# A change to a kernel

A Trainium2 kernel in raw Bass. Each change is traced through the code before it is run; then its result is given, and at the end why.

## The inputs

The reference program's inputs, by name, type and shape:

~~~text
x: float32 [4, 512, 512]
ctx_512: float32 [4, 512, 128]
mask_SxS2_bk1: bool [512, 512]
mask_BxS2_bf0: bool [4, 512]
L0_xattn_Wq: float32 [128, 128]
L0_xattn_bq: float32 [128]
L0_xattn_Wk: float32 [128, 128]
L0_xattn_bk: float32 [128]
L0_ffn_router_w: float32 [512, 8]
L0_ffn_gate_up_w: float32 [8, 512, 512]
L0_ffn_down_w: float32 [8, 256, 512]
L0_ffn_shared_gate_w: float32 [512, 256]
L0_ffn_shared_up_w: float32 [512, 256]
L0_ffn_shared_down_w: float32 [256, 512]
~~~

## The kernel

This version passes the check below. Parts that the changes do not touch are left out, as marked.

~~~python
import numpy as np
import concourse.bass as bass
from concourse import mybir
from contextlib import ExitStack
P = 128
B, S, D, H = 4, 512, 512, 128
T = B * S
TILES = T // P
RT = S // P
KC = D // P
E, K, I = 8, 2, 256
IC = I // P
SHARED = 0
CH = 2
ROUTED = (K * T + E * (P - 1)) // P
JOBS = TILES + ROUTED
EPS = 1e-5
SCALING = float(H) ** -0.5
BIG = 3e38
MASKED = -1e30
SCRATCH = 2048
XS = 4
X2S = 6
TS = 3
LAG = 2
AHEAD = 2
ROW = D + E
CHUNKS = 3 * (E + 1)
EARLY = 3 * (E - 1)
NC = K * TILES
def build(nc, x, ctx, mask, kpad, wq, bq, wk, bk, router_w, gate_up_w, down_w, sg_w, su_w, sd_w, out):
    f32r = mybir.dt.float32r
    f32, bf16, i32, u8 = mybir.dt.float32, mybir.dt.bfloat16, mybir.dt.int32, mybir.dt.uint8
    ALU, ACT, X = mybir.AluOpType, mybir.ActivationFunctionType, mybir.AxisListType.X
# ... lines 35 to 39 left out
    with stack:
        def sem(name):
            return stack.enter_context(nc.semaphore(name))
        def sems(name, n=XS):
            return [sem(f"{name}{i}") for i in range(n)]
        top_of = [(nc.sbuf_base + 31) // 32 * 32]
        size = {f32: 4, f32r: 4, bf16: 2, i32: 4, u8: 1}
        def at(offset, name, shape, dt=f32):
            return nc.alloc_sbuf_tensor_at(name, shape, dt, offset=offset, align_bytes=32)
        def new(name, shape, dt=f32):
            offset = top_of[0]
            top_of[0] = (offset + int(np.prod(shape[1:])) * size[dt] + 31) // 32 * 32
            assert top_of[0] <= nc.sbuf_usable_end
            return at(offset, name, shape, dt)
# ... lines 54 to 63 left out
        ctx_in = at(gu_hi_at + 6 * 8192, "ctx_in", [P, TILES, H])
        qkT = at(gu_hi_at + 7 * 8192, "qkT", [P, 2 * T])
        ctxT = at(dn_hi_at + 6 * 4096, "ctxT", [P, 2, S])
        mask_pen = at(dn_hi_at + 7 * 4096, "mask_pen", [P, RT, S], bf16)
        kpad_pen = at(dn_hi_at + 8 * 4096, "kpad_pen", [P, B, S], bf16)
        mask_in = at(gu_lo_at + 6 * 4096, "mask_in", [P, RT, S], u8)
        kpad_in = at(gu_lo_at + 6 * 4096 + 2048, "kpad_in", [P, B, S], u8)
        xn = at(gu_lo_at + 7 * 4096, "xn", [P, XS, D])
        wqk = at(dn_lo_at + 6 * 2048, "wqk", [P, 2, H])
        wqkT = at(dn_lo_at + 6 * 2048 + 1024, "wqkT", [P, 2, H])
        pen = at(dn_lo_at + 7 * 2048, "pen", [P, XS, S], bf16)
# ... lines 75 to 90 left out
        y = at(x2_at, "y", [P, XS, D])
        xg = at(xin_at, "xg", [P, XS, ROW])
        arena = [x2_at + XS * D * 4]
        def old(name, shape, dt=f32):
            offset = arena[0]
            arena[0] = (offset + int(np.prod(shape[1:])) * size[dt] + 31) // 32 * 32
            assert arena[0] <= xin_at + XS * D * 4
            return at(offset, name, shape, dt)
        oh = old("oh", [P, K, TILES * E])
        eq_at = arena[0]
# ... lines 101 to 107 stand in the diff
        ecmp = old("ecmp", [P, ROUTED, E], bf16)
        G = old("G", [P, NC, ROUTED], bf16)
        R = old("R", [P, NC, 2, ROUTED], bf16)
        OB = [at(x_hi_at + 2048, "OB0", [P, NC // 4, P], bf16), at(x_lo_at + 2048, "OB1", [P, NC // 4, P], bf16)]
        ident = new("ident", [P, P])
        ones = new("ones", [P, P], bf16)
        triangle = new("triangle", [P, P], bf16)
        iotap = new("iotap", [P, P], bf16)
# ... lines 116 to 122 stand in the diff
        jexpert = new("jexpert", [P, ROUTED], i32)
        jgather = new("jgather", [P, ROUTED], i32)
# ... lines 125 to 142 stand in the diff
        rw_hi = new("rw_hi", [P, KC, E], f32r)
        rw_lo = new("rw_lo", [P, KC, E], bf16)
        bqk = new("bqk", [P, 2])
        mhalf = new("mhalf", [P, 2])
        bn = new("bn", [P, XS, 2, 6])
        mv = new("mv", [P, XS, 2, 2])
        ve = new("ve", [P, XS, 2])
        rstd = new("rstd", [P, XS, 2])
        nmr = new("nmr", [P, XS])
        rowmax = new("rowmax", [P, XS])
# ... lines 153 to 156 left out
        zeros = at(x2_at + (X2S - 1) * D * 4, "zeros", [P, D])
        qT = qkT[:, 0:T]
        kT = qkT[:, T:2 * T]
        bank = [stack.enter_context(nc.psum_tensor(f"bank{i}", [P, 512], f32)) for i in range(8)]
# ... lines 161 to 166 left out
        ps_logit = bank[7][:, 0:TILES * E]
        ps_rank = bank[7][:, TILES * E:(2 * TILES + 1) * E]
        ps_map = bank[7][:, (2 * TILES + 1) * E:(2 * TILES + 1) * E + 2 * ROUTED]
# ... lines 170 to 176 left out
        ld_w, ld_b, ld_ctx0, ld_ctx, ld_mask, ld_rw = (
            sem("ld_w"), sem("ld_b"), sem("ld_ctx0"), sem("ld_ctx"), sem("ld_mask"), sem("ld_rw"))
        ld_x, ld_st, st_xn, st_y = sems("ld_x"), sems("ld_st", 3), sems("st_xn"), sems("st_y", X2S)
        gt_xg, add_y = sems("gt_xg"), sems("add_y")
        st_trash, st_p8 = sem("st_trash"), sem("st_p8")
        c_ident, c_half, c_table, zero_s = sem("c_ident"), sem("c_half"), sem("c_table"), sem("zero_s")
        hi_s, lo_s, rwhi_s, rwlo_s = sem("hi_s"), sem("lo_s"), sem("rwhi_s"), sem("rwlo_s")
        bq_ready, wT_ps, wT_ready, ctxT_ps, ctxT_ready, proj_ps, proj_ready = (
            sem("bq_ready"), sem("wT_ps"), sem("wT_ready"), sem("ctxT_ps"), sem("ctxT_ready"), sem("proj_ps"),
            sem("proj_ready"))
        pen_ready, pen_s = sem("pen_ready"), sem("pen_s")
        score_ps, raw_s, max_s, nbias_s, exp_s, rinv_s, x2_s = (
            sem("score_ps"), sem("raw_s"), sem("max_s"), sem("nbias_s"), sem("exp_s"), sem("rinv_s"), sem("x2_s"))
        bn1_s, bn2_s, mv1_s, mv2_s, ve_s, rstd_s, nmr_s, xn_s = (
            sem("bn1_s"), sem("bn2_s"), sem("mv1_s"), sem("mv2_s"), sem("ve_s"), sem("rstd_s"), sem("nmr_s"), sem("xn_s"))
        xT_ps, xhi_s, xbf_s, xlo_s, logit_ps = (
            sem("xT_ps"), sem("xhi_s"), sem("xbf_s"), sem("xlo_s"), sem("logit_ps"))
# ... lines 194 to 202 stand in the diff
        dn_src = down_w.rearrange("e (k p) d -> e p k d", p=P)
        def third(pair, c):
# ... lines 205 to 211 stand in the diff
            return 16 * (t // X2S + 1)
        @block.sync
        def _(sp):
            ctx_rows = ctx.rearrange("b (r p) h -> p (b r) h", p=P)
            sp.dma_start(wqk[:, 0, :], wq).then_inc(ld_w, 16)
            sp.dma_start(wqk[:, 1, :], wk).then_inc(ld_w, 16)
            sp.dma_start(ctx_in[:, 0:RT], ctx_rows[:, 0:RT]).then_inc(ld_ctx0, 16)
            sp.dma_start(xin[:, 0, :], x_t[0]).then_inc(ld_x[0], 16)
            sp.dma_start(ctx_in[:, RT:], ctx_rows[:, RT:]).then_inc(ld_ctx, 16)
            for t in range(1, AHEAD):
# ... lines 222 to 229 left out
            def weights(c):
                expert, i = c // 3 - 1, c % 3
                sp.wait_ge(lo_s, c - 2)
# ... lines 233 to 240 left out
            def y_store(t):
                sp.wait_ge(y_s, t + 1)
                sp.dma_start(out_t[t], x2[:, t % X2S, :]).then_inc(st_y[t % X2S], 16)
            for s in range(TILES):
                for c in chunks(s)[0:1]:
                    weights(c + 3)
                if s + XS < TILES:
                    x_load(s + XS)
                if s - LAG - 1 >= 0:
                    y_store(s - LAG - 1)
# ... lines 251 to 262 stand in the diff
            steps = [0]
            def then(ins):
                steps[0] += 1
                ins.then_inc(pool_step, 1)
                pool.wait_ge(pool_step, steps[0])
            g = nc.gpsimd
            def iota(dst, pattern, base_, mult):
                return g.iota(dst, pattern=pattern, base=base_, channel_multiplier=mult,
                              allow_small_or_imprecise_dtypes=True)
            then(g.memset(ident[:], 0.0))
# ... lines 273 to 276 left out
            def inv_std(r, first, end, number):
                g.tensor_scalar(ve[:, r, first:end], mv[:, r, first:end, 1], EPS, None, ALU.add).then_inc(ve_s, 1)
# ... lines 279 to 283 left out
            def pair_inv_std(s):
# ... lines 285 to 289 left out
                g.tensor_scalar(nmr[:, s % XS:s % XS + 1], mv[:, s % XS, 0, 0:1], rstd[:, s % XS, 0:1], -1.0,
                                ALU.mult, ALU.mult).then_inc(nmr_s, 1)
            def penalty(t):
                if t >= XS:
                    pool.wait_ge(max_s, t - XS + 1)
                g.tensor_tensor(pen[:, t % XS, :], mask_pen[:, t % RT, :], kpad_pen[:, t // RT, :],
                                ALU.add).then_inc(pen_s, 1)
            def low_part(c):
                pool.wait_ge(hi_s, c + 1)
                g.tensor_tensor(third((gu_lo, dn_lo), c), stage[:, c % 3], third((gu_hi, dn_hi), c).bitcast(f32),
                                ALU.subtract).then_inc(lo_s, 1)
# ... lines 301 to 307 left out
            g.dma_start(out_t[TILES:TILES + XS].rearrange("r p d -> p r d"),
                        zeros[:].unsqueeze(1).to_broadcast([P, XS, D])).then_inc(st_trash, 16)
            for s in range(TILES):
                if s + 2 < TILES:
                    penalty(s + 2)
                for c in chunks(s)[0:1]:
                    low_part(c)
                pair_inv_std(s)
                for c in chunks(s)[1:]:
                    low_part(c)
                if s == 4:
                    iota(idx8[:], [[-1, E]], E, 0)
                    iota(k128[:], [[P, TILES]], 0, 0)
# ... lines 321 to 327 stand in the diff
                    iota(pidx[:], [[0, (ROUTED + 1) // XS], [P, XS]], T + 1, 1)
                    for i in range(4):
                        g.memset(ntile[i][:], 0.0)
                if s == 7:
                    g.memset(ones[:], 1.0)
                    then(g.memset(triangle[:], 1.0))
                    g.affine_select(out=triangle[:], in_=triangle[:], compare_op=ALU.is_gt, fill=0.0, base=0,
                                    pattern=[[1, P]], channel_multiplier=-1).then_inc(c_table, 1)
            def late_low(c):
                place, i = c // 3, c % 3
                if i < 2:
                    t = TILES - XS + 2 * (place - 7) + i
                    pool.wait_ge(st_xn[t % XS], stored_xn(t))
                    pool.wait_ge(xT_ps, t + 1)
# ... lines 342 to 354 stand in the diff
                if n < TILES + XS:
                    pool.wait_ge(table_s, 1)
                else:
                    pool.wait_ge(h_s, n - XS + 1)
                g.indirect_dma_start(
                    out=xg[:, r, :], out_offset=None, in_=xn_dram,
                    in_offset=bass.IndirectOffsetOnAxis(ap=jgather[:, n - TILES:n - TILES + 1], axis=0),
                    bounds_check=T - 1).then_inc(gt_xg[r], 16)
            def needed(n, d):
                return pool.value_load(jneed[0:1, d - 1, n - TILES:n - TILES + 1], min_val=16,
                                       max_val=16 * (ROUTED // XS + 1))
            def scatter(n):
                r, turn = n % XS, (n - TILES) // XS
                first = n < TILES + 2 * XS - 1
                need = [] if first else [needed(n, d) for d in range(1, XS)]
                pool.wait_ge(y_s, n + 1)
                for d in range(1, XS):
                    if not first:
                        pool.wait_ge(add_y[(n - d) % XS], need[d - 1])
                    elif n - d >= TILES:
                        pool.wait_ge(add_y[(n - d) % XS], 16 * ((n - d - TILES) // XS + 1))
                g.indirect_dma_start(
                    out=out, out_offset=bass.IndirectOffsetOnAxis(ap=jscatter[:, n - TILES:n - TILES + 1], axis=0),
                    in_=y[:, r, :], in_offset=None, bounds_check=T + XS * P - 1, compute_op=ALU.add).then_inc(add_y[r], 16)
            for t in range(TILES - XS, TILES):
                pool.wait_ge(st_xn[t % XS], stored_xn(t))
# ... lines 381 to 393 stand in the diff
        def _(act):
            a = nc.scalar
            act.dma_start(bqk[:, 0:1], bq.rearrange("(p o) -> p o", o=1)).then_inc(ld_b, 16)
            act.dma_start(bqk[:, 1:2], bk.rearrange("(p o) -> p o", o=1)).then_inc(ld_b, 16)
            act.dma_start(mask_in[:], mask.rearrange("(r p) s -> p r s", p=P)).then_inc(ld_mask, 16)
            act.dma_start(kpad_in[:].rearrange("p b s -> p (b s)"),
                          kpad.rearrange("b s -> (b s)").partition_broadcast(P)).then_inc(ld_mask, 16)
            act.dma_start(rw[:], router_w.rearrange("(k p) e -> p k e", p=P)).then_inc(ld_rw, 16)
            def ctx_copy(b):
# ... lines 403 to 406 left out
            def projections(b):
                for w, dst in enumerate((qT, kT)):
                    act.wait_ge(proj_ps, 2 * b + w + 1)
                    a.activation(dst[:, b * S:(b + 1) * S], ps_proj[w][:], ACT.Identity, bias=bqk[:, w:w + 1],
                                 scale=SCALING if w == 0 else 1.0).then_inc(proj_ready, 1)
            def expo(s):
                act.wait_ge(nbias_s, s + 1)
                a.activation(ps_score[s % 2][:], ps_score[s % 2][:], ACT.Exp, bias=nbias[:, s % XS:s % XS + 1],
                             scale=rstd[:, (s - AHEAD) % XS, 1:2], accum_out=rowsum[:, s % XS:s % XS + 1]).then_inc(exp_s, 1)
# ... lines 416 to 418 left out
            def half_tanh(n):
# ... lines 420 to 422 left out
                a.activation(h[:, n % 2, :], ps_g(n)[:, 0:I], ACT.Tanh, scale=0.5).then_inc(act_s, 1)
            def x_high(n):
                act.wait_ge(xT_ps, n + 1)
                if n >= TS:
                    act.wait_ge(g_ps, n - TS + 1)
                    act.wait_ge(logit_ps, min(n - TS + 1, TILES))
                a.copy(x_hi[:, n % TS], rows_T(n)).then_inc(xhi_s, 1)
                a.copy(x_bf[:, n % TS], rows_T(n)).then_inc(xbf_s, 1)
            def h_high(n):
                act.wait_ge(hT_ps, n + 1)
                if n >= 2:
                    act.wait_ge(y_ps, n - 1)
# ... lines 435 to 440 stand in the diff
                    act.wait_ge(st_xn[s % XS], stored_xn(s - XS))
                    act.wait_ge(xT_ps, s - XS + 1)
                a.activation(xn[:, s % XS, :], x2[:, s % X2S, :], ACT.Identity, bias=nmr[:, s % XS:s % XS + 1],
                             scale=rstd[:, s % XS, 0:1]).then_inc(xn_s, 1)
            act.wait_ge(wT_ps, 1)
            a.copy(wqkT[:].rearrange("p w o -> p (w o)"), ps_wT[:, 0:2 * H]).then_inc(wT_ready, 1)
            ctx_copy(0)
            act.wait_ge(ld_b, 32)
            a.mul(bqk[:, 0:1], bqk[:, 0:1], SCALING).then_inc(bq_ready, 1)
# ... lines 450 to 454 left out
            for s in range(TILES):
                j = s - LAG
                expo(s)
                if s + 1 < B:
                    projections(s + 1)
                if s + 2 < B:
                    ctx_copy(s + 2)
                if j >= 0:
                    half_tanh(j)
                for c in chunks(s):
                    high_part(c)
                if s >= 1:
# ... lines 467 to 472 stand in the diff
                    act.wait_ge(score_ps, TILES)
                else:
                    act.wait_ge(pen_s, TILES)
                high_part(c)
# ... lines 477 to 491 stand in the diff
            a.copy(amap[:].rearrange("p a j -> p (a j)"), ps_map).then_inc(map_s, 1)
            def silu(n):
                act.wait_ge(g_ps, n + 1)
                act.wait_ge(hT_ps, n - 1)
# ... lines 496 to 503 stand in the diff
                silu(n)
                if n + 1 < JOBS:
                    x_high(n + 1)
            h_high(JOBS - 1)
        @block.vector
        def _(dve):
            v = nc.vector
            def x_stats(t):
                r = (t - AHEAD) % XS
# ... lines 513 to 518 left out
            def x2_stats(t):
                dve.wait_ge(x2_s, t + 1)
                v.bn_stats(bn[:, t % XS, 0, :], x2[:, t % X2S, :]).then_inc(bn2_s, 1)
            def x2_mean(t):
                dve.wait_ge(bn2_s, t + 1)
                v.bn_aggr(mv[:, t % XS, 0, :], bn[:, t % XS, 0, :]).then_inc(mv2_s, 1)
            def raw_scores(t):
                dve.wait_ge(score_ps, t + 1)
                dve.wait_ge(mv1_s, t + 1)
                v.scalar_tensor_tensor(ps_score[t % 2][:], xin[:, t % XS, :], mv[:, (t - AHEAD) % XS, 1, 0:1],
                                       ps_score[t % 2][:], ALU.subtract, ALU.mult).then_inc(raw_s, 1)
            def mask_and_max(t):
                dve.wait_ge(raw_s, t + 1)
                dve.wait_ge(pen_s, t + 1)
                v.tensor_tensor_reduce(out=ps_score[t % 2][:], in0=ps_score[t % 2][:], in1=pen[:, t % XS, :], scale=1.0,
                                       scalar=MASKED / 2, op0=ALU.add, op1=ALU.max,
                                       accum_out=rowmax[:, t % XS:t % XS + 1]).then_inc(max_s, 1)
            def neg_max(t):
                dve.wait_ge(max_s, t + 1)
                dve.wait_ge(rstd_s, t + 1)
                v.tensor_scalar(nbias[:, t % XS:t % XS + 1], rowmax[:, t % XS:t % XS + 1],
                                rstd[:, (t - AHEAD) % XS, 1:2], -1.0, ALU.mult, ALU.mult).then_inc(nbias_s, 1)
            def inv_sum(t):
                dve.wait_ge(exp_s, t + 1)
                v.reciprocal(rinv[:, t % XS:t % XS + 1], rowsum[:, t % XS:t % XS + 1]).then_inc(rinv_s, 1)
            def residual(t):
# ... lines 545 to 549 left out
                v.scalar_tensor_tensor(x2[:, t % X2S, :], ps_score[t % 2][:], rinv[:, t % XS:t % XS + 1],
                                       xin[:, t % XS, :], ALU.mult, ALU.add).then_inc(x2_s, 1)
            def x_low(n):
                dve.wait_ge(xbf_s, n + 1)
                if n >= TS:
                    dve.wait_ge(g_ps, n - TS + 1)
                    dve.wait_ge(logit_ps, min(n - TS + 1, TILES))
                v.tensor_tensor(x_lo[:, n % TS], rows_T(n), x_hi[:, n % TS].bitcast(f32), ALU.subtract).then_inc(xlo_s, 1)
            def h_low(n):
                dve.wait_ge(hbf_s, n + 1)
                if n >= 2:
                    dve.wait_ge(y_ps, n - 1)
                v.tensor_tensor(h_lo[:, n % 2], ps_hT[:, 0:I].rearrange("p (c t) -> p c t", c=IC),
                                h_hi[:, n % 2].bitcast(f32), ALU.subtract).then_inc(hlo_s, 1)
            def gated_shared(n):
                dve.wait_ge(act_s, n + 1)
                v.scalar_tensor_tensor(h[:, n % 2, :], h[:, n % 2, :], 1.0, ps_g(n)[:, 0:I], ALU.add,
                                       ALU.mult).then_inc(sm_s, 1)
                dve.wait_ge(sm_s, n + 1)
                v.scalar_tensor_tensor(h[:, n % 2, :], ps_g(n)[:, I:2 * I], 0.5, h[:, n % 2, :], ALU.mult,
                                       ALU.mult).then_inc(h_s, 1)
            def y_shared(n):
                dve.wait_ge(y_ps, n + 1)
                dve.wait_ge(xn_s, n + 1)
                v.tensor_tensor(x2[:, n % X2S, :], ps_y(n)[:], x2[:, n % X2S, :], ALU.add).then_inc(y_s, 1)
            dve.wait_ge(ld_mask, 32)
            v.tensor_scalar(mask_pen[:], mask_in[:], MASKED, None, ALU.mult).then_inc(pen_ready, 1)
            x_stats(0)
            x_mean(0)
            v.tensor_scalar(kpad_pen[:], kpad_in[:], MASKED, None, ALU.mult).then_inc(pen_ready, 1)
# ... lines 580 to 583 left out
            for s in range(TILES):
                j = s - LAG
                raw_scores(s)
                mask_and_max(s)
                neg_max(s)
                if s + AHEAD < TILES:
                    x_stats(s + AHEAD)
                if j >= 1:
                    h_low(j - 1)
                if s + AHEAD < TILES:
# ... lines 594 to 605 stand in the diff
            def then(ins):
                steps[0] += 1
                ins.then_inc(dve_step, 1)
                dve.wait_ge(dve_step, steps[0])
            def wide(column, shape):
                return column.unsqueeze(2).to_broadcast(shape)
            def choose():
                dve.wait_ge(c_table, 1)
                dve.wait_ge(logit_ps, TILES)
                for t in (TILES - X2S, TILES - X2S + 1):
                    dve.wait_ge(st_y[t % X2S], stored_y(t))
                v.memset(ohs[:, 0:E], 0.0)
                v.memset(ohs[:, (TILES + 1) * E:], 0.0)
                lg = ps_logit.rearrange("p (t e) -> p t e", e=E)
                ids = idx8[:].unsqueeze(1).to_broadcast([P, TILES, E])
                src = lg
                for k in range(K):
                    chosen = oh[:, k].rearrange("p (t e) -> p t e", e=E)
                    then(v.tensor_reduce(top[:, k], src, X, ALU.max))
                    then(v.tensor_tensor(eq[:], src, wide(top[:, k], [P, TILES, E]), ALU.is_equal))
                    then(v.tensor_tensor(eq[:], eq[:], ids, ALU.mult))
                    then(v.tensor_reduce(best[:], eq[:], X, ALU.max))
                    then(v.tensor_tensor(chosen, ids, wide(best[:], [P, TILES, E]), ALU.is_equal))
                    if k == 0:
# ... lines 630 to 644 stand in the diff
                then(v.tensor_reduce(ntile[0][:, 4:], cmp[:], X, ALU.add))
                for i, d in enumerate((1, 2, 4)):
                    then(v.tensor_tensor(ntile[i + 1][:, 4:], ntile[i][:, 4:], ntile[i][:, 4 - d:4 - d + E], ALU.add))
                then(v.tensor_tensor(base[:], ntile[3][:, 4:], ntile[0][:, 4:], ALU.subtract))
                then(v.scalar_tensor_tensor(place[:], base[:].unsqueeze(1).to_broadcast([P, TILES, E]), float(P),
                                            ps_rank[:, 0:TILES * E].rearrange("p (t e) -> p t e", e=E), ALU.mult, ALU.add))
            def place_of_choice():
                then(v.tensor_tensor(both2[:], oh[:], place[:].rearrange("p t e -> p (t e)").unsqueeze(1).to_broadcast(
                    [P, K, TILES * E]), ALU.mult))
                with nc.allow_low_precision("whole numbers"):
# ... lines 655 to 660 stand in the diff
                dve.wait_ge(G_s, 1)
                v.tensor_scalar(R[:, :, 0, :], G[:], tok1[:], None, ALU.mult).then_inc(R1_s, 1)
            def row_of_choice(part):
# ... lines 664 to 707 stand in the diff
                v.scalar_tensor_tensor(h[:, n % 2, :], ps_g(n)[:, I:2 * I], xg[:, n % XS, bass.ds(e + (D - 1), 1)],
                                       h[:, n % 2, :], ALU.mult, ALU.mult).then_inc(h_s, 1)
            def y_routed(n):
                dve.wait_ge(y_ps, n + 1)
                if n < TILES + XS:
                    dve.wait_ge(st_y[n % XS], 16 * ((TILES - 1 - n % XS) // X2S + 1))
                else:
                    dve.wait_ge(add_y[n % XS], 16 * ((n - TILES) // XS))
                v.tensor_copy(y[:, n % XS, :], ps_y(n)[:]).then_inc(y_s, 1)
            x_low(TILES)
            for n in range(TILES, JOBS):
                if n > TILES:
                    h_low(n - 1)
# ... lines 721 to 725 left out
            h_low(JOBS - 1)
            y_routed(JOBS - 1)
        @block.tensor
        def _(pe):
            tn = nc.tensor
            def ctx_transpose(b):
# ... lines 732 to 734 left out
                for r in range(RT):
                    last = tn.transpose(ps_ctxT[:, r * P:(r + 1) * P], ctx_in[:, b * RT + r, :], ident[:])
                last.then_inc(ctxT_ps, 1)
# ... lines 738 to 750 left out
                          stop=True).then_inc(score_ps, 1)
            def xn_transpose(t):
                pe.wait_ge(xn_s, t + 1)
                if t:
                    pe.wait_ge(xbf_s, t)
                    pe.wait_ge(xlo_s, t)
                for k in range(KC):
                    last = tn.transpose(ps_xT[0][:, k * P:(k + 1) * P], xn[:, t % XS, k * P:(k + 1) * P], ident[:])
                last.then_inc(xT_ps, 1)
# ... lines 760 to 765 stand in the diff
                for k in range(KC):
                    tn.matmul(dst, x_bf[:, t % TS, k, :], rw_lo[:, k, :], start=(k == 0), stop=False)
                for k in range(KC):
                    tn.matmul(dst, x_lo[:, t % TS, k, :], rw_hi[:, k, :], start=False, stop=False)
                for k in range(KC):
                    last = tn.matmul(dst, x_hi[:, t % TS, k, :], rw_hi[:, k, :], start=False, stop=(k == KC - 1))
                last.then_inc(logit_ps, 1)
            def gate_up_high(n, e):
                pe.wait_ge(xhi_s, n + 1)
# ... lines 775 to 780 left out
            def gate_up_low(n, e):
# ... lines 782 to 785 left out
                for k in range(KC):
                    last = tn.matmul(ps_g(n)[:], x_lo[:, n % TS, k, :], gu_hi[:, e, k, :], start=False, stop=(k == KC - 1))
                last.then_inc(g_ps, 1)
            def h_transpose(n):
                pe.wait_ge(h_s, n + 1)
                if n:
                    pe.wait_ge(hlo_s, n)
                    pe.wait_ge(hbf_s, n)
                for c in range(IC):
                    last = tn.transpose(ps_hT[:, c * P:(c + 1) * P], h[:, n % 2, c * P:(c + 1) * P], ident[:])
                last.then_inc(hT_ps, 1)
            def down(n, e):
                pe.wait_ge(hhi_s, n + 1)
                if n > TILES + 1:
                    pe.wait_ge(y_s, n - 1)
                elif n:
                    pe.wait_ge(y_s, min(n, TILES))
                for c in range(IC):
                    tn.matmul(ps_y(n)[:], h_hi[:, n % 2, c, :], dn_hi[:, e, c, :], start=(c == 0), stop=False)
                pe.wait_ge(hbf_s, n + 1)
                for c in range(IC):
                    tn.matmul(ps_y(n)[:], h_bf[:, n % 2, c, :], dn_lo[:, e, c, :], start=False, stop=False)
                pe.wait_ge(hlo_s, n + 1)
                for c in range(IC):
                    last = tn.matmul(ps_y(n)[:], h_lo[:, n % 2, c, :], dn_hi[:, e, c, :], start=False, stop=(c == IC - 1))
                last.then_inc(y_ps, 1)
            def ranks():
                pe.wait_ge(ohs_s, 1)
                pe.wait_ge(c_table, 1)
                tn.matmul(ps_rank, ones[:], ohs[:, 0:(TILES + 1) * E], start=True, stop=False)
                for d in range(2, TILES + 1):
                    tn.matmul(ps_rank[:, d * E:], ones[:], ohs[:, E:(TILES + 2 - d) * E], start=False, stop=False)
                last = tn.matmul(ps_rank, triangle[:], ohs[:, E:], start=False, stop=True)
                last.then_inc(rank_ps, 1)
            def job_rows(part):
                n = NC // 4
                pe.wait_ge(OB_s, part + 1)
                for i in range(part * n, (part + 1) * n):
                    last = tn.matmul(ps_map, OB[part % 2][:, i - part * n, :], R[:, i].rearrange("p m j -> p (m j)"),
                                     start=(i == 0), stop=(i == NC - 1))
                last.then_inc(map_ps, 1)
            pe.wait_ge(c_ident, 1)
            pe.wait_ge(ld_w, 32)
            for w in range(2):
                last = tn.transpose(ps_wT[:, w * H:(w + 1) * H], wqk[:, w, :], ident[:])
            last.then_inc(wT_ps, 1)
# ... lines 832 to 835 left out
            for s in range(TILES):
# ... lines 837 to 841 left out
                if j == 0:
                    pe.wait_ge(lo_s, 3)
                if j >= 0:
                    gate_up_high(j, SHARED)
                    gate_up_low(j, SHARED)
                if j >= 1:
                    down(j - 1, SHARED)
                if s >= 1:
                    xn_transpose(s - 1)
                if s + 1 < TILES:
                    scores(s + 1)
                if j >= 0:
                    h_transpose(j)
                    logits(j)
            gate_up_high(TILES - 2, SHARED)
            gate_up_low(TILES - 2, SHARED)
# ... lines 858 to 875 stand in the diff
                    pe.wait_ge(xbf_s, n - 1)
                    pe.wait_ge(xlo_s, n - 1)
                elif n == TILES:
                    pe.wait_ge(xbf_s, TILES)
                    pe.wait_ge(xlo_s, TILES)
                for k in range(KC):
                    last = tn.transpose(ps_xT[n % 2][:, k * P:(k + 1) * P], xg[:, n % XS, k * P:(k + 1) * P], ident[:])
# ... lines 883 to 892 stand in the diff
                gate_up_low(n, e)
                if n + 1 < JOBS:
                    x_transpose(n + 1)
                if n > TILES:
                    down(n - 1, before)
                before = e
            h_transpose(JOBS - 1)
            down(JOBS - 1, before)
_INS = ['x', 'ctx_512', 'mask_SxS2_bk1', 'mask_BxS2_bf0', 'L0_xattn_Wq', 'L0_xattn_bq', 'L0_xattn_Wk',
# ... lines 902 to 916 left out
~~~

## The check

Each version is built for the chip and then run in the instruction-level simulator with its race detector on. The run must end, and the outputs must be finite and agree with the reference within bounds. A version can fail by a data race, a semaphore race, a deadlock, NaN or inf, wrong values, a read of memory that it has not written, or a refusal by the build. The simulator fills memory that was never written with NaN and refuses most reads of bytes that still belong to an earlier tile.

## Change 1, to the kernel above

~~~diff
--- before.py
+++ after.py
@@ -101,7 +101,11 @@
         eq = old("eq", [P, TILES, E])
         lg2 = old("lg2", [P, TILES, E])
         both = at(eq_at, "both", [P, K, TILES * E])
+        both2_at = arena[0]
         both2 = old("both2", [P, K, TILES * E])
+        amap = at(both2_at, "amap", [P, 2, ROUTED])
+        tok = at(both2_at + 320, "tok", [P, ROUTED])
+        hole = at(both2_at + 480, "hole", [P, ROUTED])
         place = old("place", [P, TILES, E])
         other = at(arena[0], "other", [P, XS - 1, ROUTED])
         cmp = old("cmp", [P, E, TILES])
@@ -116,7 +120,7 @@
         idx8 = new("idx8", [P, E])
         k128 = new("k128", [P, TILES])
         jcol = new("jcol", [P, ROUTED])
-        t128 = new("t128", [P, K, TILES])
+        jlow = new("jlow", [P, XS], i32)
         tok1 = new("tok1", [P, 1])
         pidx = new("pidx", [P, ROUTED + 1])
         turns16 = new("turns16", [P, ROUTED + 1])
@@ -125,18 +129,15 @@
         jscatter = new("jscatter", [P, ROUTED], i32)
         jneed = new("jneed", [P, XS - 1, ROUTED], i32)
         efl = new("efl", [P, ROUTED])
-        amap = new("amap", [P, 2, ROUTED])
-        tok = new("tok", [P, ROUTED])
-        hole = new("hole", [P, ROUTED])
         ohs = at(x_bf_at + 1024, "ohs", [P, (TILES + 2) * E], bf16)
         p8 = at(x_bf_at + 1024 + 288, "p8", [P, TILES, E])
         top = new("top", [P, K, TILES])
         best = new("best", [P, TILES])
-        pexp = new("pexp", [P, K, TILES])
-        prob = new("prob", [P, K, TILES])
+        pexp = new("pexp", [P, TILES, E])
         slot = new("slot", [P, NC], i32)
         job = new("job", [P, NC], i32)
         row = new("row", [P, NC], i32)
+        rowf = new("rowf", [P, NC])
         ntile = [new(f"ntile{i}", [P, 4 + E]) for i in range(4)]
         base = new("base", [P, E])
         rw = new("rw", [P, KC, E])
@@ -194,9 +195,9 @@
         g_ps, act_s, sm_s, h_s, hT_ps, hhi_s, hbf_s, hlo_s, y_ps, y_s = (
             sem("g_ps"), sem("act_s"), sem("sm_s"), sem("h_s"), sem("hT_ps"), sem("hhi_s"), sem("hbf_s"), sem("hlo_s"),
             sem("y_ps"), sem("y_s"))
-        top_s, pexp_s, p8_s, ohs_s, rank_ps, G_s, R0_s, R1_s, OB_s, map_ps, map_s, expert_s, table_s = (
-            sem("top_s"), sem("pexp_s"), sem("p8_s"), sem("ohs_s"), sem("rank_ps"), sem("G_s"), sem("R0_s"), sem("R1_s"),
-            sem("OB_s"), sem("map_ps"), sem("map_s"), sem("expert_s"), sem("table_s"))
+        pexp_s, p8_s, ohs_s, rank_ps, G_s, R0_s, R1_s, OB_s, map_ps, map_s, expert_s, row_s, table_s, scatter_s, need_s = (
+            sem("pexp_s"), sem("p8_s"), sem("ohs_s"), sem("rank_ps"), sem("G_s"), sem("R0_s"), sem("R1_s"),
+            sem("OB_s"), sem("map_ps"), sem("map_s"), sem("expert_s"), sem("row_s"), sem("table_s"), sem("scatter_s"), sem("need_s"))
         pool_step, dve_step = sem("pool_step"), sem("dve_step")
         block = stack.enter_context(nc.Block())
         gu_src = gate_up_w.rearrange("e (k p) f -> e p k f", p=P)
@@ -205,7 +206,7 @@
             place, i = c // 3, c % 3
             return pair[0][:, place, CH * i:CH * (i + 1), :] if i < 2 else pair[1][:, place]
         def chunks(s):
-            return range(2 * s, 2 * s + 2) if s < 5 else range(s + 5, s + 6)
+            return range(2 * s, 2 * s + 2) if s < 6 else range(s + 6, s + 7) if s < TILES - 1 else range(0)
         def stored_xn(t):
             return 16 * (t // XS + 1)
         def stored_y(t):
@@ -251,12 +252,12 @@
                 for c in chunks(s)[1:]:
                     weights(c + 3)
                 xn_store(s)
-            y_store(TILES - 3)
             for c in range(EARLY + 3, CHUNKS):
                 weights(c)
-            y_store(TILES - 2)
+            y_store(TILES - 3)
             sp.wait_ge(p8_s, 1)
             sp.dma_start(xn_dram.rearrange("(t p) d -> p t d", p=P)[:, :, D:ROW], p8[:]).then_inc(st_p8, 16)
+            y_store(TILES - 2)
             y_store(TILES - 1)
         @block.gpsimd
         def _(pool):
@@ -321,7 +322,6 @@
                     iota(iotap[:], [[1, P]], 0, 0)
                 if s == 5:
                     iota(jcol[:], [[1, ROUTED]], 0, 0)
-                    iota(t128[:], [[0, K], [P, TILES]], 0, 0)
                     iota(tok1[:], [[0, 1]], 1, 1)
                 if s == 6:
                     iota(turns16[:], [[16, (ROUTED + 1) // XS], [0, XS]], 0, 0)
@@ -342,13 +342,7 @@
                 else:
                     pool.wait_ge(max_s, TILES)
                 low_part(c)
-            for c in range(EARLY, EARLY + 4):
-                late_low(c)
-            pool.wait_ge(G_s, 1)
-            g.tensor_tensor(R[:, :, 1, :], G[:],
-                            t128[:].rearrange("p k t -> p (k t)").unsqueeze(2).to_broadcast([P, NC, ROUTED]),
-                            ALU.mult).then_inc(R0_s, 1)
-            for c in range(EARLY + 4, CHUNKS):
+            for c in range(EARLY, EARLY + 3):
                 late_low(c)
             def gather(n):
                 r = n % XS
@@ -381,13 +375,17 @@
             pool.wait_ge(st_p8, 16)
             for n in range(TILES, TILES + XS):
                 gather(n)
+            for c in range(EARLY + 3, CHUNKS):
+                late_low(c)
             for t in range(TILES - X2S, TILES):
                 pool.wait_ge(st_y[t % X2S], stored_y(t))
             pool.wait_ge(st_trash, 16)
+            pool.wait_ge(scatter_s, 1)
+            pool.wait_ge(need_s, XS - 1)
             for n in range(TILES, JOBS):
-                scatter(n)
                 if n + XS < JOBS:
                     gather(n + XS)
+                scatter(n)
             for n in range(JOBS - XS, JOBS):
                 pool.wait_ge(add_y[n % XS], 16 * ((n - TILES) // XS + 1))
         @block.scalar
@@ -435,6 +433,9 @@
                 bank_ = ps_hT[:, 0:I].rearrange("p (c t) -> p c t", c=IC)
                 a.copy(h_hi[:, n % 2], bank_).then_inc(hhi_s, 1)
                 a.copy(h_bf[:, n % 2], bank_).then_inc(hbf_s, 1)
+            def chosen_exp(t):
+                act.wait_ge(logit_ps, t + 1)
+                a.activation(pexp[:, t, :], ps_logit[:, E * t:E * (t + 1)], ACT.Exp, scale=-1.0).then_inc(pexp_s, 1)
             def normal(s):
                 act.wait_ge(nmr_s, s + 1)
                 if s >= XS:
@@ -467,6 +468,7 @@
                     x_high(s - 1)
                 if j >= 0:
                     h_high(j)
+                    chosen_exp(j)
                 normal(s)
             def late_high(c):
                 if c % 3 < 2:
@@ -477,15 +479,19 @@
             half_tanh(TILES - 2)
             x_high(TILES - 1)
             h_high(TILES - 2)
-            late_high(EARLY)
+            chosen_exp(TILES - 2)
+            chosen_exp(TILES - 1)
+            for c in range(EARLY, EARLY + 3):
+                late_high(c)
             half_tanh(TILES - 1)
-            late_high(EARLY + 1)
-            late_high(EARLY + 2)
-            act.wait_ge(top_s, 1)
-            a.activation(pexp[:], top[:], ACT.Exp, scale=-1.0).then_inc(pexp_s, 1)
-            h_high(TILES - 1)
             act.wait_ge(c_half, 1)
             a.activation(spent[:], mhalf[:, 0:1], ACT.Silu)
+            act.wait_ge(G_s, 1)
+            for t in range(TILES):
+                last = a.mul(R[:].rearrange("p (k t) m j -> p k t m j", k=K)[:, :, t, 1, :],
+                             G[:].rearrange("p (k t) j -> p k t j", k=K)[:, :, t, :], float(P * t))
+            last.then_inc(R0_s, 1)
+            h_high(TILES - 1)
             for c in range(EARLY + 3, CHUNKS):
                 late_high(c)
             act.wait_ge(map_ps, 4)
@@ -496,8 +502,8 @@
                 e = act.value_load(jexpert[0:1, n - TILES:n - TILES + 1], min_val=1, max_val=E)
                 a.activation(h[:, n % 2, :], ps_g(n)[:, 0:I], ACT.Silu,
                              scale=xg[:, n % XS, bass.ds(e + (D - 1), 1)]).then_inc(act_s, 1)
+            x_high(TILES)
             act.wait_ge(expert_s, 1)
-            x_high(TILES)
             for n in range(TILES, JOBS):
                 if n > TILES:
                     h_high(n - 1)
@@ -594,12 +600,17 @@
                     x_mean(s + AHEAD)
                 inv_sum(s)
                 residual(s)
+                if s == TILES - 1:
+                    x2_stats(s)
+                    x2_mean(s)
                 if j >= 0:
                     gated_shared(j)
-                x2_stats(s)
+                if s < TILES - 1:
+                    x2_stats(s)
                 if j >= 1:
                     y_shared(j - 1)
-                x2_mean(s)
+                if s < TILES - 1:
+                    x2_mean(s)
                 if s >= 1:
                     x_low(s - 1)
             steps = [0]
@@ -630,15 +641,10 @@
                         then(v.scalar_tensor_tensor(lg2[:], chosen, -BIG, lg, ALU.mult, ALU.add))
                         src = lg2[:]
                 v.tensor_tensor(ohs[:, E:(TILES + 1) * E], oh[:, 0], oh[:, 1], ALU.add).then_inc(ohs_s, 1)
-                v.tensor_scalar(top[:], top[:], -88.0, BIG, ALU.max, ALU.min).then_inc(top_s, 1)
             def weights_of_choices():
-                dve.wait_ge(pexp_s, 1)
-                then(v.tensor_scalar(prob[:], pexp[:], 1.0, None, ALU.add))
-                then(v.reciprocal(prob[:], prob[:]))
-                then(v.tensor_tensor(both[:].rearrange("p k (t e) -> p (k t) e", e=E),
-                                     oh[:].rearrange("p k (t e) -> p (k t) e", e=E),
-                                     wide(prob[:].rearrange("p k t -> p (k t)"), [P, NC, E]), ALU.mult))
-                v.tensor_tensor(p8[:].rearrange("p t e -> p (t e)"), both[:, 0], both[:, 1], ALU.add).then_inc(p8_s, 1)
+                dve.wait_ge(pexp_s, TILES)
+                then(v.tensor_scalar(p8[:], pexp[:], BIG, 1.0, ALU.min, ALU.add))
+                v.reciprocal(p8[:], p8[:]).then_inc(p8_s, 1)
             def count():
                 dve.wait_ge(rank_ps, 1)
                 then(v.tensor_tensor(cmp[:], wide(ps_rank[:, TILES * E:], [P, E, TILES]), k128[:].unsqueeze(1).to_broadcast([P, E, TILES]), ALU.is_gt))
@@ -655,6 +661,7 @@
                     then(v.tensor_reduce(slot[:], both2[:].rearrange("p k (t e) -> p (k t) e", e=E), X, ALU.add))
                 v.tensor_scalar(job[:], slot[:], 7, None, ALU.logical_shift_right)
                 then(v.tensor_scalar(row[:], slot[:], P - 1, None, ALU.bitwise_and))
+                v.tensor_copy(rowf[:], row[:]).then_inc(row_s, 1)
             def job_of_choice():
                 v.tensor_tensor(G[:], wide(job[:], [P, NC, ROUTED]), jcol[:].unsqueeze(1).to_broadcast([P, NC, ROUTED]),
                                 ALU.is_equal).then_inc(G_s, 1)
@@ -664,44 +671,50 @@
                 n = NC // 4
                 if part >= 2:
                     dve.wait_ge(map_ps, part - 1)
-                v.tensor_tensor(OB[part % 2][:], iotap[:].unsqueeze(1).to_broadcast([P, n, P]),
-                                wide(row[:, part * n:(part + 1) * n], [P, n, P]), ALU.is_equal).then_inc(OB_s, 1)
+                dve.wait_ge(row_s, 1)
+                for i in range(n):
+                    last = v.tensor_scalar(OB[part % 2][:, i, :], iotap[:], rowf[:, part * n + i:part * n + i + 1], None,
+                                           ALU.is_equal)
+                last.then_inc(OB_s, 1)
             def job_experts():
                 then(v.tensor_tensor(ecmp[:], wide(jcol[:], [P, ROUTED, E]),
                                      ntile[3][:, 4:].unsqueeze(1).to_broadcast([P, ROUTED, E]), ALU.is_ge))
                 then(v.tensor_reduce(efl[:], ecmp[:], X, ALU.add))
-                v.tensor_scalar(jexpert[:], efl[:], float(E - 1), 1.0, ALU.min, ALU.add).then_inc(expert_s, 1)
+                then(v.tensor_scalar(jexpert[:], efl[:], float(E - 1), 1.0, ALU.min, ALU.add))
+                v.tensor_scalar(jlow[:], jexpert[:, 0:XS], 3.0, 3.0, ALU.mult, ALU.add).then_inc(expert_s, 1)
+            def scatter_waits():
                 for d in range(1, XS):
                     then(v.tensor_tensor(other[:, d - 1, d:], efl[:, d:], efl[:, 0:ROUTED - d], ALU.not_equal))
                     v.scalar_tensor_tensor(jneed[:, d - 1, d:], other[:, d - 1, d:], 16.0, turns16[:, 0:ROUTED - d],
-                                           ALU.mult, ALU.add)
+                                           ALU.mult, ALU.add).then_inc(need_s, 1)
             def tables():
                 dve.wait_ge(map_s, 1)
                 then(v.tensor_tensor(tok[:], amap[:, 0], amap[:, 1], ALU.add))
-                v.tensor_scalar(jgather[:], tok[:], -1.0, 0.0, ALU.add, ALU.max)
+                v.tensor_scalar(jgather[:], tok[:], -1.0, 0.0, ALU.add, ALU.max).then_inc(table_s, 1)
                 then(v.tensor_scalar(hole[:], tok[:], 0.0, None, ALU.is_equal))
                 then(v.tensor_tensor(hole[:], hole[:], pidx[:, 0:ROUTED], ALU.mult))
-                v.scalar_tensor_tensor(jscatter[:], tok[:], -1.0, hole[:], ALU.add, ALU.add).then_inc(table_s, 1)
+                v.scalar_tensor_tensor(jscatter[:], tok[:], -1.0, hole[:], ALU.add, ALU.add).then_inc(scatter_s, 1)
             gated_shared(TILES - 2)
             h_low(TILES - 3)
             x_low(TILES - 1)
             y_shared(TILES - 3)
             choose()
-            gated_shared(TILES - 1)
             h_low(TILES - 2)
-            y_shared(TILES - 2)
+            weights_of_choices()
             count()
             place_of_choice()
             job_of_choice()
             row_of_choice(0)
             row_of_choice(1)
-            h_low(TILES - 1)
             row_of_choice(2)
             row_of_choice(3)
-            weights_of_choices()
             job_experts()
+            tables()
+            gated_shared(TILES - 1)
+            scatter_waits()
+            y_shared(TILES - 2)
+            h_low(TILES - 1)
             y_shared(TILES - 1)
-            tables()
             def gated(n):
                 dve.wait_ge(act_s, n + 1)
                 e = dve.value_load(jexpert[0:1, n - TILES:n - TILES + 1], min_val=1, max_val=E)
@@ -760,6 +773,8 @@
             def logits(t):
                 if t == 0:
                     pe.wait_ge(rwlo_s, 1)
+                else:
+                    pe.wait_ge(pexp_s, t)
                 pe.wait_ge(xlo_s, t + 1)
                 pe.wait_ge(xbf_s, t + 1)
                 dst = ps_logit[:, E * t:E * (t + 1)]
@@ -858,18 +873,19 @@
             xn_transpose(TILES - 1)
             logits(TILES - 2)
             down(TILES - 3, SHARED)
+            h_transpose(TILES - 2)
             logits(TILES - 1)
-            h_transpose(TILES - 2)
             gate_up_high(TILES - 1, SHARED)
             gate_up_low(TILES - 1, SHARED)
+            pe.wait_ge(pexp_s, TILES)
+            ranks()
             down(TILES - 2, SHARED)
-            ranks()
-            h_transpose(TILES - 1)
-            down(TILES - 1, SHARED)
             pe.wait_ge(R0_s, 1)
             pe.wait_ge(R1_s, 1)
             for part in range(4):
                 job_rows(part)
+            h_transpose(TILES - 1)
+            down(TILES - 1, SHARED)
             def x_transpose(n):
                 pe.wait_ge(gt_xg[n % XS], 16 * ((n - TILES) // XS + 1))
                 if n > TILES + 1:
@@ -883,10 +899,14 @@
                 last.then_inc(xT_ps, 1)
             pe.wait_ge(expert_s, 1)
             x_transpose(TILES)
-            pe.wait_ge(lo_s, CHUNKS)
             before = None
             for n in range(TILES, JOBS):
                 e = pe.value_load(jexpert[0:1, n - TILES:n - TILES + 1], min_val=0, max_val=E)
+                if n < TILES + XS:
+                    low = pe.value_load(jlow[0:1, n - TILES:n - TILES + 1], min_val=6, max_val=CHUNKS)
+                    pe.wait_ge(lo_s, low)
+                else:
+                    pe.wait_ge(lo_s, CHUNKS)
                 gate_up_high(n, e)
                 if n > TILES:
                     h_transpose(n - 1)
~~~

### Trace

1. The diff, hunk by hunk.
   - Arena: `amap`, `tok`, `hole` move onto `both2` at +0, +320, +480.
   - Tiles: `t128` goes and `jlow` [P,4] i32 comes. `prob` goes, `pexp` becomes [P,16,8], `rowf` [P,32] comes.
   - Semaphores: `top_s` goes; `row_s`, `scatter_s`, `need_s` come.
   - `chunks`: a new split of 0..20.
   - SP: `y_store(13)` and `y_store(14)` move around the late weights and the `p8` store.
   - Pool: the `t128` iota and the R product go; late low parts split at 24; new waits; gather goes before scatter.
   - ACT: `chosen_exp` reads `ps_logit` (bank 7); the R product arrives; the tail is reordered; `x_high(TILES)` goes before `expert_s`.
   - DVE: stats of tile 15 move up; `p8` is computed for all experts; `rowf` and the OB loop change; `tables()` and `gated_shared(15)` are reordered.
   - PE: `logits` waits on `pexp_s`; the tail is reordered; `lo_s` is waited per job through `jlow`.

2. Constants and overlay. TILES = 16, ROUTED = 5112 // 128 = 39, JOBS = 55, NC = 32. `both2` is 1024 bytes; `amap` needs 312 (≤ 320), `tok` ends at 476, `hole` at 636. Can `amap` land while `both2` is read? `both2` is last read by the `slot` reduce under `then`. `amap` is written after `act.wait_ge(map_ps, 4)`, which needs `OB_s` 4, issued by DVE after that. Ordered. The tiles taken with `new` shrink: 896 bytes go (128 + 320 + 160 + 160 + 128), while `jlow`, `rowf` and the growth of `pexp` add 32 + 128 + 384 = 544.

3. `chunks`. s = 0..5 gives 0..11, s = 6..14 gives 12..20, s = 15 gives none: 21 = EARLY. The SP loop with `weights(c + 3)` reaches 23, then 24..26. Every chunk is covered once. Late parts on ACT and Pool run 21..23, then 24..26, also complete. `jlow` is 3e + 3 for e in 1..8, so 6..27; expert e's last chunk is 3e + 2, and a count of 3e + 3 covers it.

4. `p8` and `ohs` lie in `x_bf` slot 1, as does tile 16 (16 % 3 = 1). Could `x_high(16)`, now ahead of the `expert_s` wait, destroy them? It waits `xT_ps` 17. PE's `x_transpose(16)` waits `gt_xg[0]`, whose gather follows `pool.wait_ge(st_p8, 16)`, and PE passed `ranks()` earlier. Both readers are finished. The OB tiles in slot 1 of `x_hi` and `x_lo` are likewise read by `job_rows` before that transpose.

5. Loop of `chosen_exp`. At s = 2, j = 0: ACT waits `logit_ps` 1, and PE issues `logits(0)` with no `pexp_s` wait. At s = 9, j = 7: `logits(7)` waits `pexp_s` 7, supplied by `chosen_exp(6)` at ACT s = 8. At s = 15, `logits(13)` waits 13, from `chosen_exp(12)`. After the loop `logits(14)` waits 14, from `chosen_exp(13)`. `h_transpose(14)` is now before `logits(15)`, so ACT's `h_high(14)` can pass and `chosen_exp(14)` gives 15. This chain closes without a cycle.

6. DVE at s = 15: does the earlier `x2_mean(15)` overwrite `mv[:, 3, 0]` before Pool has used it for tile 11? At s = 14, `y_shared(11)` waited `xn_s` 12; `normal(11)` waited `nmr_s` 12, so Pool's read is over.

7. Bank 7 at `logit_ps` 16: `chosen_exp(15)` on ACT and the first `tensor_reduce` of `choose()` on DVE both read `ps_logit` once it reaches 16. Is there a wait between them? `choose()` waits `c_table`, `logit_ps` and `st_y`, not `pexp_s`. The Trainium skill's PSUM page says read against read on one bank and quadrant collides on the chip. Two reads leave the data itself unordered but unchanged; whether the simulator's check reports them is not shown. It stays a possible fault.

8. The tail of ACT, in order: `late_high` 21..23, `half_tanh(15)`, `act.wait_ge(G_s, 1)`, the 16 products with `R0_s`, `h_high(TILES - 1)`, late highs 24..26, `act.wait_ge(map_ps, 4)`, then `a.copy(amap...).then_inc(map_s, 1)`. `h_high(15)` starts with `act.wait_ge(hT_ps, n + 1)`, so 16.

9. Who supplies `hT_ps` 16? Only `h_transpose(15)`, now after the four `job_rows` on PE. `job_rows` need `R0_s`, `R1_s` and `OB_s` 1..4, all reachable: ACT gives `R0_s` before `h_high(15)`, and DVE runs rows 0..3, with parts 2 and 3 waiting `map_ps` 1 and 2. So PE reaches `h_transpose(15)`, whose first line is `pe.wait_ge(h_s, n + 1)`: 16.

10. Who supplies `h_s` 16? Tiles 0..14 give 15; the sixteenth increment ends `gated_shared(15)`. DVE's new order is `job_experts()`, `tables()`, `gated_shared(TILES - 1)`. `tables()` opens with `dve.wait_ge(map_s, 1)`. Is there another increment of `map_s`? The one printed is the `amap` copy on ACT, behind `h_high(15)`.

11. The ring: ACT in `h_high(15)` waits `hT_ps` 16 from PE; PE in `h_transpose(15)` waits `h_s` 16 from DVE; DVE in `tables()` waits `map_s` 1 from ACT, later in ACT's own stream. Could ACT skip ahead? The Trainium skill's PSUM page calls the ScalarE and VectorE queues strict FIFO, and the wait precedes the copy on the same stream. Could a routed `gated(n)` raise `h_s`? It comes later still on DVE. In the old order `gated_shared(15)` and PE's `h_transpose(15)` came before both `job_rows` and `tables()`, so `h_high(15)` was fed without `map_s`. The ring is new, and no timing avoids it.

12. Remaining places. `table_s` after `jgather`: the gather overwrites `ecmp`, `G` and `R` in the `xin` bytes, but `map_s` already implies that `job_rows` ended, and DVE's read of `ecmp` is under `then` before `tables()`, so that would be ordered. `jscatter` and `jneed` are covered by `scatter_s` 1 and `need_s` 3. With gather first, `gather(n + XS)` waits `h_s` n + 1, which does not depend on `scatter(n)`. `rowf` is a [P,1] f32 scalar operand and is covered by `row_s`. These hold, and the kernel never reaches most of them.

13. Weighing: the read pair of step 7 comes earlier but is only possible as a report. The ring of steps 8 to 11 is certain on every schedule. The forecast is a hang with ACT at `hT_ps` 16, PE at `h_s` 16 and DVE at `map_s` 1, before any routed job is computed.

Verdict before the run: it deadlocks (chance of passing: 3 in 100).

### Result

The version failed with a data race.

~~~text
PsumBankConflict: PSUM bank conflict (core 0): DVE READ(bank7) and the earlier Activation READ(bank7) both use PSUM bank 7, partitions 0-31, and nothing orders them: the earlier instruction is Activation instruction #166 and engine DVE is only synchronized with Activation instructions through #165.
Prior Instruction I-2212 : ACT Activation wait:S[logit_ps]>=16 out=[dt.float32@pexp_113_set+120:[[128, 128], [1, 8]]] in=[dt.float32@bank7_set+120:[[512, 128], [1, 8]], 0, -1, 0] func=ActivationFunctionType.Exp  update:S[pexp_s]++1
Current Instruction I-3873 : DVE TensorReduce out=[dt.float32@top_111_set:[[32, 128], [1, 16]]] in=[dt.float32@bank7_set:[[512, 128], [8, 16], [1, 8]]] op=AluOpType.max axis=AxisListType.X  update:S[dve_step]++1
~~~

## Trying a fix

Step 7 found this: Activation #166, I-2212, is `chosen_exp(15)`; DVE's I-3873 is the first `tensor_reduce` of `choose()`, and both read bank 7. `choose()` needs `pexp_s` 16. The ring of steps 8 to 11 stays behind it, so `h_high(15)` must follow the `amap` copy.

~~~diff
--- before.py
+++ after.py
@@ -492,9 +492,9 @@
                              G[:].rearrange("p (k t) j -> p k t j", k=K)[:, :, t, :], float(P * t))
             last.then_inc(R0_s, 1)
-            h_high(TILES - 1)
             for c in range(EARLY + 3, CHUNKS):
                 late_high(c)
             act.wait_ge(map_ps, 4)
             a.copy(amap[:].rearrange("p a j -> p (a j)"), ps_map).then_inc(map_s, 1)
+            h_high(TILES - 1)
             def silu(n):
                 act.wait_ge(g_ps, n + 1)
@@ -624,4 +624,5 @@
                 dve.wait_ge(c_table, 1)
                 dve.wait_ge(logit_ps, TILES)
+                dve.wait_ge(pexp_s, TILES)
                 for t in (TILES - X2S, TILES - X2S + 1):
                     dve.wait_ge(st_y[t % X2S], stored_y(t))
~~~

`pexp_s` 16 orders every `chosen_exp` before the first read in `choose()`, and its feeders, `gated_shared(14)` and `x_low(15)`, precede that wait. The `amap` copy now needs only `map_ps` 4, so `tables()`, `gated_shared(15)`, `h_transpose(15)` and `h_high(15)` follow in turn, all before `x_high(16)`. No space or count changes. The main risk is a further fault in the reordered tail or behind a left-out line; passing is likelier than not. Chance of passing: 82 in 100.

The patched version passed the check.

The pass confirms that the patched version has neither the reported conflict nor a deadlock; it was not run on a chip. No run tested the `h_high` move alone. "must follow the `amap` copy" is too strong: `gated_shared(TILES - 1)` ahead of `tables()` would also open the ring. The patch cures, giving up the overlap of `chosen_exp(15)` with DVE's first reduce. The `pexp_s` wait in `weights_of_choices()` is now redundant.

## Why change 1 failed

The deciding rule is the message's, and the Trainium skill's PSUM page agrees: two engines on one bank and quadrant collide, reads included, and colliding readers mostly get wrong data. In the kernel before the change ACT's `Exp` read `top` in SBUF, so DVE alone read the logits.

The second fault has its own rule: a wait hangs when its only supplier stands behind it through a closed chain of in-order streams. Before the change `gated_shared(TILES - 1)` preceded `tables()`, so `h_high(TILES - 1)` never depended on `map_s`.

On that page's measurements, a run on a chip would be exposed to the bank collision whenever the two reads overlap in time. The simulator run itself does not show that.

The trace in hindsight. Step 7 named the exact pair, then went wrong with "Two reads leave the data itself unordered but unchanged". The page it cites says colliding readers mostly get wrong data.

Step 13 then ranked this as "only possible as a report". The missing order is in the program on every schedule, and it is met before `tables()`, so the ring could not come first.

The ring of steps 8 to 11 follows from the printed lines, but no run showed it. The patched version does not have it, because its `amap` copy comes ahead of `h_high(TILES - 1)`. The recounts in steps 2, 3 and 5 hold.

To carry over. When a change makes a second engine read a PSUM bank directly, look for a wait that orders it against the other engine's reads of that bank and quadrant, even when both only read. Rank such a missing order by where the program meets it, ahead of a later deadlock.
